# A change to a kernel

A Trainium2 kernel in raw Bass. Each change is traced through the code before it is run; then its result is given, and at the end why.

## The kernel

This version passes the check below. Parts that the changes do not touch are left out, as marked.

~~~python
from contextlib import ExitStack
import concourse.bass as bass
from concourse import mybir
F32 = mybir.dt.float32
BF16 = mybir.dt.bfloat16
I32 = mybir.dt.int32
ALU = mybir.AluOpType
ACT = mybir.ActivationFunctionType
AX = mybir.AxisListType.X
P = 128
D = 64
DE = 32
EJ = 4
EW = EJ * D
ER = 2 * EJ
EC = ER * D
EG = P * EJ
R = 16
RD = R * D
K = RD // P
STEP = P * R
# ... lines 22 to 29 left out
CUBIC0 = 20.35420036315918
SQUEEZE = 237.76480398581353
# ... lines 32 to 38 stand in the diff
PUTS_AHEAD = 18
LEAD = 3
# ... lines 41 to 46 stand in the diff
    def after(self, step, k=None):
        return step * self.incs + (self.incs if k is None else k)
    def part(self, eng, step, k):
        if step >= 0:
            eng.wait_ge(self.sem, step * self.incs + k)
    def done(self, eng, step):
        self.part(eng, step, self.incs)
class Slots:
    def __init__(self, sems, incs=16, before=0):
        self.sems, self.incs, self.before = sems, incs, before
    def of(self, step):
        return self.sems[(self.before + step) % len(self.sems)]
    def after(self, step):
        return ((self.before + step) // len(self.sems) + 1) * self.incs
    def done(self, eng, step):
        if step >= 0:
            eng.wait_ge(self.of(step), self.after(step))
    def all_done(self, eng, steps):
# ... lines 65 to 71 stand in the diff
    PT = (N - NS * STEP) // R
    NG = E // EG
    assert PT * R + NS * STEP == N and PT <= P and NG == NS and PT * EJ + NG * EG == E
    assert N < 1 << 20 and NS % 2 == 0
    S = NS + 1
    G = NG + 1
    PAIRS = NS // 2 + 1
    H1, H2 = 80, 96
    with ExitStack() as ctx:
        def sb(name, shape, dt=F32):
            return ctx.enter_context(nc.sbuf_tensor(name, shape, dt))
# ... lines 83 to 86 left out
        def stage(name, incs=1):
            return Stage(sem(name), incs)
        def slots(name, n, incs=16):
            return Slots([sem(f"{name}{q}") for q in range(n)], incs)
# ... lines 91 to 94 left out
        edge_agg = nc.dram_tensor("edge_agg", (G, P, EW), F32).ap()
        prev_row = nc.dram_tensor("prev_row", (E,), F32).ap()
        next_row = nc.dram_tensor("next_row", (E,), F32).ap()
        ident = sb("ident", [P, P])
# ... lines 99 to 109 left out
        wres2, wc1_node, wc1, wm2 = at["wres2"], at["wc1_node"], at["wc1"], at["wm2"][0:H1, :]
        wconv = at["wconv"][0:D + 1, :]
        wc2 = at["wc2"][0:H2 + 1, :]
        wm1, wm1_edge = at["wm1"], at["wm1_edge"]
        bres2, bm1, bm2, bc1, bc2 = at["bres2"], at["bm1"][0:H1, :], at["bm2"], at["bc1"][0:H2, :], at["bc2"]
# ... lines 115 to 123 left out
        xt = [sb(f"xt{q}", [P, RD]) for q in range(XS)]
        xc = [sb(f"xc{q}", [P, RD]) for q in range(CS)]
        sq = [sb(f"sq{q}", [P, RD]) for q in range(2)]
        hT = sb("hT", [P, RD])
        rT = [sb(f"rT{q}", [P, RD]) for q in range(2)]
        part = [sb(f"part{q}", [P, RD]) for q in range(4)]
# ... lines 130 to 135 stand in the diff
        rsum = sb("rsum", [P, 2 * S])
        rsq = sb("rsq", [P, S])
        stat = sb("stat", [P, 5, 2 * R + 2 * ER])
        flat = gout[1]
# ... lines 140 to 143 left out
        spare = cT[0][:, :, :].rearrange("p a n -> p (a n)")
        bias_rest = spare[0:D + 1, 0:2 * D].rearrange("p (i d) -> p i d", i=2)
        bias_part = spare[0:D + 1, 2 * D:5 * D].bitcast(BF16)[:, 0:3 * D].rearrange("p (i d) -> p i d", i=3)
# ... lines 147 to 159 stand in the diff
        mask = [same[0], same[1]] + [t_[:, q * EG:(q + 1) * EG] for t_ in (rb[0], rb[1], xc[0]) for q in range(2)]
        fillT = sums
        fill_b = sb("fill_b", [D + 1, 2 * D])
        attr = sb("attr", [P, EG])
        m1T, m2T = heT, xe[0:2]
# ... lines 165 to 172 stand in the diff
        gram_sum = sb("gram_sum", [P, 1])
        bnw = heT[0][:, :].rearrange("p (i d) -> p i d", d=D)
        W = [pb(f"banks{i}") for i in range(4)]
        def bank(i):
            return W[i // 2][:, (i % 2) * HALF:(i % 2 + 1) * HALF]
        bank_sum = bank(3)
# ... lines 179 to 186 left out
        s_b = sem("vector_bias_parts")
        s_put = sem("put_indices_ready")
        s_zero = sem("agg_rows_zeroed")
        s_bnd = sem("bn_vector")
# ... lines 191 to 205 left out
        X_st = slots("gathered_rows_stashed", GS)
        E_sm = slots("same_next_loaded", 2)
        E_ctr = stage("edge_centered", 2)
# ... lines 209 to 221 left out
        E_st = slots("edge_r_stored", 6)
        E_f = stage("agg_ready", 3)
        E_stat = stage("edge_stats_added")
        G_p = slots("agg_scattered", 4, 16 * EJ)
        G_a = slots("edge_agg_gathered", RS, 16 * EJ)
        Y_st = Slots(X_st.sems, before=G)
# ... lines 228 to 256 stand in the diff
        C_sq = stage("edge_x2_squared")
        C_ss = stage("edge_x2_squares_summed")
# ... lines 259 to 262 left out
        C_m1 = stage("message1_product")
# ... lines 264 to 268 left out
        C_cg = stage("edge_c_gelu")
        C_o = stage("pair_out_product")
# ... lines 271 to 277 stand in the diff
                return a[s * STEP:(s + 1) * STEP, :].rearrange("(p r) d -> p (r d)", r=R)
            return a[main:N, :].rearrange("(p r) d -> p (r d)", r=R)
        def nodes_of(s):
            return P if s < NS else PT
        def edges_of(g):
            return P if g < NG else PT
# ... lines 284 to 287 left out
        def is_step(s):
            return 0 <= s < S
        def is_group(g):
            return 0 <= g < G
        ROUNDS = LEAD + PAIRS + 2
        def node_pair(t_):
            if t_ < 0 or t_ in EDGES_ONLY:
                return [None, None]
            i = t_ - sum(1 for e in EDGES_ONLY if e < t_)
            return [s if is_step(s) else None for s in (2 * i, 2 * i + 1)]
        def edge_pair(t_):
            return 2 * (t_ - LEAD), 2 * (t_ - LEAD) + 1
        def gathered_by(us):
            n = (us - 12.0) / 11.8
# ... lines 302 to 309 stand in the diff
            return a.rearrange("p (r d) -> p r d", d=D)
        def side(a, k):
            return a.rearrange("p (j s d) -> p j s d", s=2, d=D)[:, :, k, :]
# ... lines 313 to 322 left out
        def _(sp):
            def load_x(s):
                A_ctr.done(sp, s - XS)
                p = nodes_of(s)
                sp.dma_start(xt[s % XS][0:p, :], dense_rows(x, s)).then_inc(A_x.of(s), 16)
# ... lines 328 to 357 left out
            def zero_rows(s):
                p = nodes_of(s)
                sp.dma_start(dense_rows(agg_rows, s), zero[0:p, :]).then_inc(s_zero, 16)
            stashed = 0
# ... lines 362 to 364 left out
            for t_ in range(ROUNDS):
# ... lines 366 to 368 left out
                stashed = stash_to(gathered_by(now))
# ... lines 370 to 380 left out
                if t_ >= LEAD:
                    stashed = stash_to(gathered_by(now + 9.0))
# ... lines 383 to 385 left out
                if t_ >= LEAD:
                    stashed = stash_to(gathered_by(now + 18.0))
            def load_rows(s):
                if s < XS:
                    sp.wait_ge(A_ctr.sem, A_ctr.after(S - 1))
# ... lines 391 to 399 stand in the diff
                    A_st.all_done(sp, S)
                elif s == 2:
                    sp.wait_ge(E_t.sem, E_t.after(G - 1))
                    sp.wait_ge(E_w.sem, E_w.after(G - 1))
                B_rb.done(sp, s - RB)
                p = nodes_of(s)
                sp.dma_start(blocks(rt[s % RB][:, :], p), blocks(r_rows[s], p)).then_inc(B_r.of(s), 16)
# ... lines 407 to 413 stand in the diff
                    E_st.all_done(sp, G)
# ... lines 415 to 422 stand in the diff
            def load_prev(g):
                C_ms.done(sp, g - MS)
# ... lines 425 to 433 stand in the diff
                    p = edges_of(g)
                    sp.wait_ge(G_a.of(g), G_a.after(g))
                    sp.dma_start(edge_agg[g][0:p, :], agg_ring[g % RS][0:p, :]).then_inc(Y_st.of(g), 16)
            stashed = 0
            for s in range(4):
                load_rows(s)
            for s in range(2):
# ... lines 441 to 467 stand in the diff
                a = 2 * i
# ... lines 469 to 479 stand in the diff
            C_put.all_done(sp, G)
        @block.gpsimd
        def _(pool):
            A = nc.gpsimd
            A.memset(ident[:, :], 0.0).then_inc(s_c, 1)
# ... lines 485 to 509 left out
            def put_agg(n):
                g = group_of(n)
                p = edges_of(g)
                G_p.done(pool, n - 4)
                pool.wait_ge(E_f.sem, E_f.after(n))
                waits_end()
                for j in range(EJ):
# ... lines 517 to 541 stand in the diff
                pool.wait_ge(C_fin.sem, C_fin.after(g))
                waits_end()
                for j in range(EJ):
                    scatter(out, idx_of(put_last, g, j, p), agg_of(g, p)[:, j * D:(j + 1) * D], C_put.of(g))
            for n in range(G):
# ... lines 547 to 549 left out
                if n == FIRST_PUT:
                    pool.wait_ge(s_put, 2)
                    pool.wait_ge(s_zero, 16 * S)
                if n > FIRST_PUT and (n - FIRST_PUT) % 3 == 0:
# ... lines 554 to 576 stand in the diff
                if g == last:
                    B_st.all_done(pool, S)
                due = min(g - 9, 2 * (g - last))
                while put < due:
# ... lines 581 to 586 left out
        def _(dve):
# ... lines 588 to 599 left out
            def in_stage(st, step):
                k = [0]
                def done(ins):
                    k[0] += 1
                    ins.then_inc(st.sem, 1)
                    st.part(dve, step, k[0])
# ... lines 606 to 611 left out
            def setup_weights():
                dve.wait_ge(s_w, 16)
                V.tensor_copy(bias_part[:, 0, :], bias_in).then_inc(s_b, 1)
                dve.wait_ge(s_b, 1)
                for i in range(2):
                    V.tensor_tensor(bias_rest[:, i, :], bias_rest[:, 0, :] if i else bias_in, bias_part[:, i, :],
                                    ALU.subtract).then_inc(s_b, 1)
                    dve.wait_ge(s_b, 2 + 2 * i)
                    V.tensor_copy(bias_part[:, i + 1, :], bias_rest[:, i, :]).then_inc(s_b, 1)
                    dve.wait_ge(s_b, 3 + 2 * i)
# ... lines 622 to 628 stand in the diff
                for k in range(2):
                    V.tensor_tensor(flat[0:FP, (3 + k) * FC:(4 + k) * FC], flat[0:FP, k * FC:(k + 1) * FC].bitcast(I32),
# ... lines 631 to 636 left out
                V.tensor_scalar(first[:, :], same_prev, -1.0, 1.0, ALU.mult, ALU.add).then_inc(s_v, 1)
                V.scalar_tensor_tensor(out=put_first[:, :], in0=same_prev, scalar=float(BEYOND), in1=dst_idx,
                                       op0=ALU.mult, op1=ALU.add).then_inc(s_put, 1)
                V.scalar_tensor_tensor(out=put_last[:, :], in0=same_next, scalar=float(BEYOND), in1=dst_idx,
                                       op0=ALU.mult, op1=ALU.add).then_inc(s_put, 1)
# ... lines 642 to 644 left out
            def sum_squares(total, squares, squared, step, st):
                squared.done(dve, step)
                V.tensor_reduce(total, rows(squares), AX, ALU.add).then_inc(st.sem, 1)
# ... lines 648 to 651 left out
            def subtract_mean(tile, source, total, st, step, k):
                V.tensor_reduce(total, rows(source), AX, ALU.add).then_inc(st.sem, 1)
                st.part(dve, step, k)
                V.scalar_tensor_tensor(out=rows(tile), in0=per_row(total), scalar=-1.0 / D, in1=rows(source),
                                       op0=ALU.mult, op1=ALU.add).then_inc(st.sem, 1)
            def relu_scale(tile, source, deviation, st):
                V.scalar_tensor_tensor(out=tile, in0=source, scalar=0.0, in1=per_row(deviation), op0=ALU.max,
                                       op1=ALU.mult).then_inc(st.sem, 1)
            def dstat(i, s, p):
                return stat[0:p, i, (s % 2) * R:(s % 2 + 1) * R]
# ... lines 662 to 676 left out
            def edge_score(n):
                p = edges_of(group_of(n))
                t_ = ec[n % 4][0:p, :]
# ... lines 680 to 758 left out
            def link(ins):
                c[0] += 1
                ins.then_inc(s_bnd, 1)
                dve.wait_ge(s_bnd, c[0])
            dve.wait_ge(A_relu.sem, A_relu.after(S - 1))
            dve.wait_ge(A_rsq.sem, A_rsq.after(S - 1))
# ... lines 765 to 791 left out
            def setup_fill():
# ... lines 793 to 796 left out
                dve.wait_ge(s_fill, 1)
# ... lines 798 to 848 stand in the diff
                dve.wait_ge(C_ft.sem, C_ft.after(g))
                dve.wait_ge(C_sm.of(g), C_sm.after(g))
                C_as.done(dve, g - 2)
                C_fs.done(dve, g - 1)
                carry = fillT[1 - g % 2][0:D, EG - 1:EG] if g else 0.0
                V.tensor_tensor_scan(fillT[g % 2][0:D, 0:c_], mask[g % MS][0:D, 0:c_], bank(0)[0:D, 0:c_], carry,
                                     ALU.mult, ALU.add).then_inc(C_fs.sem, 1)
# ... lines 856 to 861 left out
            def edge_h2(g):
                p = edges_of(g)
                t_ = ec[g % 4][0:p, :]
# ... lines 865 to 867 left out
                here = rows(agg_of(g, p))
                V.tensor_tensor(here, here, side(t_, 0), ALU.add).then_inc(C_h.sem, 1)
            def message_scan(g):
                c_ = edges_of(g) * EJ
                dve.wait_ge(C_g2.sem, C_g2.after(g))
                dve.wait_ge(C_sm.of(g), C_sm.after(g))
# ... lines 874 to 876 left out
                V.tensor_tensor_scan(pairT[g % 4][D:P, 0:c_], mask[g % MS][D:P, 0:c_], m2T[g % 2][D:P, 0:c_], carry,
                                     ALU.mult, ALU.add).then_inc(C_ms.sem, 1)
            def edge_final(g):
                p = edges_of(g)
                here = rows(agg_of(g, p))
# ... lines 882 to 889 left out
            for i in range(PAIRS + 3):
                a, b = 2 * i, 2 * i + 1
                pair = [g for g in (a, b) if is_group(g)]
# ... lines 893 to 920 left out
        def _(act):
            A = nc.scalar
            act.wait_ge(s_w, 16)
            def square(s, ready, summed, st):
                p = nodes_of(s)
                ready.done(act, s)
                summed.done(act, s - 2)
                A.activation(sq[s % 2][0:p, :], xc[s % CS][0:p, :], ACT.Square).then_inc(st.sem, 1)
# ... lines 929 to 1023 left out
                    copy_heT(b)
                    edge_exp(b)
# ... lines 1026 to 1088 stand in the diff
                act.wait_ge(C_t.sem, C_t.after(g))
                C_c.done(act, g - 4)
                C_ms.done(act, g - 3)
                if g == 0:
                    act.wait_ge(B_ss.sem, B_ss.after(S - 1))
                A.activation(pairT[g % 4][:, 0:c], bank(3)[:, 0:c], ACT.Copy).then_inc(C_tc.sem, 1)
            def copy_dst_x2(g):
# ... lines 1096 to 1106 stand in the diff
                C_ms.done(act, g - 2)
                if g == 0:
                    B_st.all_done(act, S)
                A.activation(m2T[g % 2][D:P, 0:c], bank(0)[D:P, 0:c], ACT.Gelu, bias=bm2[D:P, :])\
                 .then_inc(C_g2.sem, 1)
            def edge_gelu_c(g):
# ... lines 1113 to 1115 left out
                if g == 0:
                    act.wait_ge(B_rb.sem, B_rb.after(S - 1))
# ... lines 1118 to 1125 left out
            for i in range(PAIRS + 3):
# ... lines 1127 to 1131 left out
                    edge_gelu_c(u)
                if is_group(p):
                    edge_gelu1(p)
                if is_group(q):
                    copy_edge(q)
                if is_group(a):
                    edge_square(a, edges_of(a), C_f, C_ss, C_sq)
                    copy_dst_x2(a)
                if is_group(v):
                    edge_gelu_c(v)
# ... lines 1142 to 1154 left out
        def _(pe):
            T = nc.tensor
# ... lines 1157 to 1159 left out
            def transpose_h(s, b, to, st):
                p = nodes_of(s)
                for i in range(4):
                    c = (4 * b + i) * P
                    ins = T.transpose(to[:, c:c + p], xc[s % CS][0:p, c:c + P], ident[0:p, 0:p])
                ins.then_inc(st.sem, 1)
# ... lines 1166 to 1177 left out
            def transpose_weighted(n):
# ... lines 1179 to 1181 left out
                for j in range(EJ):
                    ins = T.transpose(bank(4 + n % 2)[0:D + 1, j * p:(j + 1) * p], weighted[n % 2][0:p, j, :],
                                      ident[0:p, 0:p])
                ins.then_inc(E_wt.sem, 1)
            def conv_product(n):
# ... lines 1187 to 1189 left out
                for j in range(EJ):
                    ins = T.matmul(bank(2 + 5 * (n % 2))[0:p, j * (D + 1):(j + 1) * (D + 1)], sums[n % 2][:, j * p:(j + 1) * p],
                                   wconv[:, :], start=(j == 0), stop=(j == EJ - 1))
                ins.then_inc(E_acc.sem, 1)
            def transpose_edges(n):
# ... lines 1195 to 1197 left out
                for j in range(EJ):
                    ins = T.transpose(bank(6)[:, j * P:j * P + p], ec[n % 4][0:p, j * P:(j + 1) * P], ident[0:p, 0:p])
                ins.then_inc(E_t.sem, 1)
            def edge_r_product(n):
# ... lines 1202 to 1208 left out
                T.matmul(bank(6)[0:p, :], ones16[:, 0:p], b_res, start=False, stop=True).then_inc(E_r.sem, 1)
            def edge_stats(n):
# ... lines 1211 to 1214 left out
                here, r_dst = agg_of(g, p), side(rr[n % 6][0:p, :], 0)
                T.matmul(bank_sum[:, 0:EW], ones[0:p, :], here, start=(n == 0), stop=False)
                for k in range(2):
                    two = here[:, k * P:(k + 1) * P]
                    T.matmul(bank_sum[:, EW:EW + P], two, r_dst[:, 2 * k:2 * k + 2, :], start=False, stop=False)
                    ins = T.matmul(bank_sum[:, EW + P:EW + 2 * P], two, two, start=False,
                                   stop=(n == G - 1 and k == 1))
                ins.then_inc(E_stat.sem, 1)
# ... lines 1223 to 1241 left out
                        conv_product(n - 2)
            pe.wait_ge(s_bnd, BN_PARTS)
# ... lines 1244 to 1264 stand in the diff
                if b:
                    pe.wait_ge(B_cg.sem, B_cg.after(s, 1))
# ... lines 1267 to 1294 stand in the diff
                if is_step(q):
                    transpose_h2(q, 0)
# ... lines 1297 to 1315 stand in the diff
            def sum_edges(g):
                p = edges_of(g)
                to = bank(1 + g % 2)[0:p, :]
                C_f.done(pe, g - 2)
                C_xd.done(pe, g - 2)
                if g == 0:
                    pe.wait_ge(B_ht.sem, B_ht.after(S - 1))
                    pe.wait_ge(s_fill, 6)
                pe.wait_ge(C_x.of(g), C_x.after(g))
                T.matmul(to, ident[0:p, 0:p], rr[g % 6][0:p, :], start=True, stop=False)
                pe.wait_ge(C_fs.sem, C_fs.after(g))
                for j in range(EJ):
                    ins = T.matmul(to[:, j * P:(j + 1) * P], fillT[g % 2][0:D + 1, j * p:(j + 1) * p], fill_b[:, :],
                                   start=False, stop=(j == EJ - 1))
                ins.then_inc(C_as.sem, 1)
            def transpose_pair(g):
# ... lines 1332 to 1334 left out
                if g == 0:
                    pe.wait_ge(B_ht.sem, B_ht.after(S - 1))
                for j in range(EJ):
                    ins = T.transpose(bank(3)[:, j * p:(j + 1) * p], ec[g % 4][0:p, j * P:(j + 1) * P], ident[0:p, 0:p])
                ins.then_inc(C_t.sem, 1)
            def message1(g):
                c = edges_of(g) * EJ
                k = (g % 4) * DE
                pe.wait_ge(C_ea.of(g), C_ea.after(g))
                C_g1.done(pe, g - 1)
                if g == 0:
                    pe.wait_ge(B_cg.sem, B_cg.after(S - 1))
                T.matmul(bank(5)[0:H1, 0:c], wm1_edge[k:k + DE, :], attr[k:k + DE, 0:c], start=True, stop=False)
                pe.wait_ge(C_tc.sem, C_tc.after(g))
                T.matmul(bank(5)[0:H1, 0:c], wm1[:, :], pairT[g % 4][:, 0:c], start=False, stop=True)\
                 .then_inc(C_m1.sem, 1)
# ... lines 1351 to 1362 left out
            def pair_out(k):
# ... lines 1364 to 1366 left out
                for g in range(2 * k, min(2 * k + 2, G)):
# ... lines 1368 to 1370 left out
                    ins = T.matmul(bank(6)[h:h + D, 0:c], wc2[0:H2, :], ecT[g % 2][0:H2, 0:c], start=True, stop=True)
                ins.then_inc(C_o.sem, 1)
            def pair_back(k):
# ... lines 1374 to 1379 left out
                for j in range(EJ):
                    ins = T.transpose(bank(7)[0:p, j * P:j * P + w], outT[k % 2][0:w, j * p:(j + 1) * p], ident[0:w, 0:w])
# ... lines 1382 to 1421 left out
BN_DONE = 29
# ... lines 1423 to 1451 left out
    return np.concatenate([out[name] for name, _ in PACKED], axis=1)
def edge_layout(src, dst):
    import numpy as np
    E = len(src)
    G = -(-E // EG)
# ... lines 1457 to 1460 left out
    idx = np.zeros((P, 4, G, EJ), np.int32)
    main = (G - 1) * EG
    idx[:, :, :G - 1] = four[:, :main].reshape(4, G - 1, EJ, P).transpose(3, 0, 1, 2)
    rest = four[:, main:E].reshape(4, EJ, -1)
# ... lines 1465 to 1470 stand in the diff
def kernel(**inputs):
    import numpy as np
    import concourse.bacc as bacc
# ... lines 1474 to 1479 stand in the diff
    for name, a in laid.items():
        a = np.ascontiguousarray(a)
# ... lines 1482 to 1487 left out
~~~

## The check

Each version is built for the chip and then run in the instruction-level simulator with its race detector on. The run must end, and the outputs must be finite and agree with the reference within bounds. A version can fail by a data race, a semaphore race, a deadlock, NaN or inf, wrong values, a read of memory that it has not written, or a refusal by the build. The simulator fills memory that was never written with NaN and refuses most reads of bytes that still belong to an earlier tile.

## Change 1, to the kernel above

~~~diff
--- before.py
+++ after.py
@@ -32,7 +32,8 @@
 NEWTON = 8
 XS = 6
 CS = 3
-RS = 4
+RS = 8
+HS = 5
 GS = 8
 XB = 8
 RB = 4
@@ -41,6 +42,7 @@
 FIRST_PUT = 30
 EDGES_ONLY = (9, 16, 23)
 MS = 8
+MI = 4
 class Stage:
     def __init__(self, sem, incs=1):
         self.sem, self.incs = sem, incs
@@ -65,7 +67,7 @@
         for s in range(max(0, steps - len(self.sems)), steps):
             self.done(eng, s)
 def program(nc, t, out):
-    x, eaT = t["x"], t["edge_attr_t"]
+    x, xT, eaT = t["x"], t["x_t"], t["edge_attr_t"]
     N = x.shape[0]
     E = eaT.shape[1]
     NS = N // STEP
@@ -130,6 +132,7 @@
         xb = xt + part[0:2]
         rt = rT + part[2:4]
         rb = [sb(f"rb{q}", [P, RD]) for q in range(2)]
+        cen = sb("cen", [P, P])
         cT = [sb(f"cT{b}", [H2 + 1, 2, HALF]) for b in range(2)]
         gout = [sb(f"gout{q}", [P, RD]) for q in range(2)]
         r_junk, zero = rb[0], rb[1]
@@ -147,13 +150,16 @@
         agg = sb("agg", [P, G * EW])
         xe = [part[q // 2][:, (q % 2) * EC:(q % 2 + 1) * EC] for q in range(4)]
         ec = [part[2 + q // 2][:, (q % 2) * EC:(q % 2 + 1) * EC] for q in range(4)]
-        esq = [sb(f"esq{q}", [P, EC]) for q in range(2)]
+        esq_pair = sb("esq_pair", [P, 2 * EC])
+        esq = [esq_pair[:, q * EC:(q + 1) * EC] for q in range(2)]
         rr = [sb(f"rr{q}", [P, EC]) for q in range(6)]
         prod = sb("prod", [P, EW])
         score = [sb(f"score{q}", [P, EJ]) for q in range(2)]
         weighted = [sb(f"weighted{q}", [P, EJ, D + 1]) for q in range(2)]
         sums = [sb(f"sums{q}", [D + 1, EG]) for q in range(2)]
-        heT = [sb(f"heT{q}", [P, EG]) for q in range(2)]
+        heT_pair = sb("heT_pair", [P, 2 * EG])
+        heT = [heT_pair[:, q * EG:(q + 1) * EG] for q in range(2)]
+        hx = [esq_pair, xc[0], xc[1], xc[2], heT_pair]
         inv = [sb(f"inv{q}", [P, EJ]) for q in range(2)]
         gram = sb("gram", [P, 2, P])
         same = [sb(f"same{q}", [P, EG]) for q in range(2)]
@@ -165,8 +171,11 @@
         ecT = [rT[0][:, q * EG:(q + 1) * EG] for q in range(2)]
         outT = [rT[1][:, q * EG:(q + 1) * EG] for q in range(2)]
         pairT = [sq[q // 2][:, (q % 2) * EG:(q % 2 + 1) * EG] for q in range(4)]
-        x_ring = [sb(f"x_ring{q}", [P, EC]) for q in range(2)] + [gout[0][:, 0:EC], gout[0][:, EC:2 * EC]] + xe
-        agg_ring = [sb(f"agg_ring{q}", [P, EW]) for q in range(RS)]
+        x_own = [sb(f"x_ring{q}", [P, EC]) for q in range(2)]
+        x_ring = x_own + [gout[0][:, 0:EC], gout[0][:, EC:2 * EC]] + xe
+        agg_in = [sb(f"agg_in{q}", [P, EW]) for q in range(MI)]
+        agg_ring = [sb(f"agg_ring{q}", [P, EW]) for q in range(RS // 2)] + \
+                   [t_[:, k * EW:(k + 1) * EW] for t_ in x_own for k in range(2)]
         bncol = sb("bncol", [P, 2])
         bnz = sb("bnz", [P, 2, D])
         bne = sb("bne", [P, D])
@@ -228,29 +237,29 @@
         B_x = Slots(A_x.sems, before=S)
         B_r = slots("r_loaded", RB)
         B_rb = stage("r_normed")
-        B_rt = stage("r_transposed")
-        B_f = stage("x2_centered", 3)
+        B_f = stage("x2_made")
+        B_cen = stage("x2_centered")
         B_sq = stage("x2_squared")
         B_ss = stage("x2_squares_summed")
         B_inv = stage("x2_deviations_inverted", NEWTON + 1)
         B_h = stage("h2_ready")
-        B_y = stage("h2_added_to_x2")
         B_t = stage("h2_transposed", 2)
         B_ht = stage("h2T_copied", 2)
         B_c = stage("c_product", 2)
         B_cg = stage("c_gelu", 2)
         B_o = stage("out_product", 2)
         B_og = stage("out_gelu", 2)
+        B_bk = stage("x2_and_out_rows_summed")
         B_fin = stage("final_row_ready")
         B_st = slots("final_rows_stored", XB)
         C_ld = Slots(E_st.sems, before=G)
-        C_ga = slots("gathered_agg_added", 4)
+        C_ga = slots("gathered_agg_loaded", MI)
         C_x = slots("edge_x_added", 4)
         C_ea = slots("edge_attr_loaded", 4)
         C_sm = slots("same_prev_loaded", MS)
         C_ft = stage("agg_transposed")
         C_fs = stage("agg_filled")
-        C_ra = stage("edge_r_scaled")
+        C_ra = stage("edge_r_scaled", 2)
         C_as = stage("edge_x2_summed")
         C_xd = stage("dst_x2_copied")
         C_f = stage("edge_x2_centered", 2)
@@ -271,7 +280,7 @@
         C_og = stage("pair_out_gelu")
         C_bt = stage("pair_out_transposed")
         C_fin = stage("dst_final_ready")
-        C_put = slots("final_rows_scattered", 4, 16 * EJ)
+        C_put = Slots(G_p.sems, 16 * EJ, before=G)
         main = NS * STEP
         def dense_rows(a, s):
             if s < NS:
@@ -302,8 +311,8 @@
             return max(0, min(G, int(n if n < FIRST_PUT else FIRST_PUT + 0.87 * (n - FIRST_PUT))))
         def round_start(t_):
             return 11.6 * min(t_, LEAD) + 24.6 * max(t_ - LEAD, 0)
-        def agg_groups(s):
-            return PUTS_AHEAD + s + 1 + (s + 1) // 6
+        def agg_gathered(i):
+            return max(0, min(G, 3 * i - 30))
         def blocks(a, p):
             return a if p == P else a.rearrange("f (k n) -> f k n", n=P)[:, :, 0:p]
         def rows(a):
@@ -391,9 +400,8 @@
                 elif s == XS:
                     sp.wait_ge(E_ctr.sem, E_ctr.after(G - 1))
                     X_st.all_done(sp, G)
-                B_st.done(sp, s - XB)
-                p = nodes_of(s)
-                sp.dma_start(xb[s % XB][0:p, :], dense_rows(x, s)).then_inc(B_x.of(s), 16)
+                B_bk.done(sp, s - XB)
+                sp.dma_start(xb[s % XB][:, :], xT[s]).then_inc(B_x.of(s), 16)
             def load_r(s):
                 if s == 0:
                     sp.wait_ge(A_rsq.sem, A_rsq.after(S - 1))
@@ -407,7 +415,7 @@
             def store_final(s):
                 sp.wait_ge(B_fin.sem, B_fin.after(s))
                 p = nodes_of(s)
-                sp.dma_start(dense_rows(out, s), xb[s % XB][0:p, :]).then_inc(B_st.of(s), 16)
+                sp.dma_start(dense_rows(out, s), hx[s % HS][0:p, :]).then_inc(B_st.of(s), 16)
             def load_edges(g):
                 C_as.done(sp, g - 6)
                 if g < 6:
@@ -415,8 +423,12 @@
                     sp.wait_ge(E_stat.sem, E_stat.after(G - 1))
                 p = edges_of(g)
                 sp.dma_start(rr[g % 6][0:p, :], edge_r[g][0:p, :]).then_inc(C_ld.of(g), 16)
+            def load_agg(g):
+                C_ra.part(sp, g - MI, 1)
+                p = edges_of(g)
+                sp.wait_ge(Y_st.of(g), Y_st.after(g))
+                sp.dma_start(agg_in[g % MI][0:p, :], edge_agg[g][0:p, :]).then_inc(C_ga.of(g), 16)
             def load_attr(g):
-                C_m1.done(sp, g - 4)
                 c = edges_of(g) * EJ
                 q = (g % 4) * DE
                 sp.dma_start(attr[q:q + DE, 0:c], eaT[:, g * EG:g * EG + c]).then_inc(C_ea.of(g), 16)
@@ -425,9 +437,9 @@
                 if g < 2:
                     sp.wait_ge(E_scan.sem, E_scan.after(G - 1))
                 elif g < MS:
-                    sp.wait_ge(B_rt.sem, B_rt.after(S - 1))
-                    sp.wait_ge(B_t.sem, B_t.after(S - 1))
-                    sp.wait_ge(B_y.sem, B_y.after(S - 1))
+                    B_f.done(sp, S - 1)
+                    if g >= MS - 2:
+                        B_st.all_done(sp, S)
                 load_same(mask[g % MS], prev_row, g, g, 0, P, C_sm)
             def stash_agg(g0, g1):
                 for g in range(g0, g1):
@@ -441,27 +453,28 @@
                 load_r(s)
             for s in range(4, XB):
                 load_rows(s)
-            for s in range(2, RB):
+            for s in range(2, RB + 2):
                 load_r(s)
             for i in range(PAIRS + 2):
                 a = 2 * i
-                for s in (a + RB, a + RB + 1):
+                for s in (a + RB + 2, a + RB + 3):
                     if is_step(s):
                         load_r(s)
+                for s in (a + 4, a + 5):
+                    if s >= XB and is_step(s):
+                        load_rows(s)
                 if i == PAIRS - 1:
                     for g in range(2):
                         load_prev(g)
                     for g in range(6):
                         if g < 4:
                             load_attr(g)
+                            load_agg(g)
                         load_edges(g)
-                for s in (a - 3, a - 2):
+                for s in (a - 4, a - 3):
                     if is_step(s):
                         store_final(s)
-                for s in (a - 5 + XB, a - 4 + XB):
-                    if s >= XB and is_step(s):
-                        load_rows(s)
-                due = min(G, max(stashed, agg_groups(min(a - 2, S - 1)) - G))
+                due = max(stashed, agg_gathered(i))
                 stash_agg(stashed, due)
                 stashed = due
             for i in range(PAIRS + 1):
@@ -469,11 +482,11 @@
                 if i == 0:
                     for g in range(2, 4):
                         load_prev(g)
-                for g, do in ((a + 6, load_edges), (a + 7, load_edges), (a + 4, load_prev), (a + 5, load_prev),
-                              (a + 4, load_attr), (a + 5, load_attr)):
+                for g, do in ((a + 4, load_agg), (a + 6, load_edges), (a + 5, load_agg), (a + 7, load_edges),
+                              (a + 4, load_prev), (a + 5, load_prev)):
                     if is_group(g):
                         do(g)
-                due = max(stashed, min(G, agg_groups(S - 1) - G + a + 3))
+                due = max(stashed, min(G, agg_gathered(PAIRS + 1) + a + 2))
                 stash_agg(stashed, due)
                 stashed = due
             B_st.all_done(sp, S)
@@ -517,25 +530,16 @@
                     scatter(agg_rows, idx_of(put_first, g, j, p), agg_of(g, p)[:, j * D:(j + 1) * D], G_p.of(n))
             def gather_agg(g):
                 p = edges_of(g)
+                if g == RS // 2:
+                    X_st.all_done(pool, G)
                 Y_st.done(pool, g - RS)
                 waits_end()
                 for j in range(EJ):
                     gather(agg_ring[g % RS][0:p, j * D:(j + 1) * D], agg_rows, idx_of(src_idx, g, j, p), G_a.of(g))
-            def add_agg(g):
-                p = edges_of(g)
-                pool.wait_ge(C_ld.of(g), C_ld.after(g))
-                pool.wait_ge(Y_st.of(g), Y_st.after(g))
-                A.dma_start(side(rr[g % 6][0:p, :], 1), rows(edge_agg[g][0:p, :]), accum_op=ALU.add)\
-                 .then_inc(C_ga.of(g), 16)
             def add_x(g):
                 p = edges_of(g)
                 C_ra.done(pool, g)
                 A.dma_start(rr[g % 6][0:p, :], edge_x[g][0:p, :], accum_op=ALU.add).then_inc(C_x.of(g), 16)
-            def add_h2(s):
-                p = nodes_of(s)
-                pool.wait_ge(B_h.sem, B_h.after(s))
-                here = xb[s % XB][0:p, :]
-                A.tensor_tensor(here, here, xc[s % CS][0:p, :], ALU.add).then_inc(B_y.sem, 1)
             def put_final(g):
                 p = edges_of(g)
                 C_put.done(pool, g - 4)
@@ -554,23 +558,16 @@
                     put_agg((n - FIRST_PUT) // 3 - 1)
             for n in range((G - 1 - FIRST_PUT) // 3, PUTS_AHEAD):
                 put_agg(n)
-            for s in range(S):
-                add_h2(s)
-                for n in range(agg_groups(s - 1), agg_groups(s)):
-                    if is_group(n):
-                        put_agg(n)
-                    if n == G:
-                        G_p.all_done(pool, G)
-                    if is_group(n - G):
-                        gather_agg(n - G)
-            ahead = agg_groups(S - 1) - G
+            for n in range(PUTS_AHEAD, G):
+                put_agg(n)
+            G_p.all_done(pool, G)
+            ahead = G - 6
             last = G - ahead
+            E_ctr.done(pool, G - 1)
+            for g in range(ahead):
+                gather_agg(g)
             put = 0
-            for g in range(2):
-                add_agg(g)
             for g in range(G):
-                if is_group(g + 2):
-                    add_agg(g + 2)
                 add_x(g)
                 if is_group(g + ahead):
                     gather_agg(g + ahead)
@@ -622,7 +619,13 @@
                 for i in range(3):
                     V.tensor_copy(bias16[32 * i:32 * i + 1, :, :],
                                   cols(bias_part[32 * i:32 * i + 1, i, :], K)).then_inc(s_b, 1)
+                V.memset(cen[:, :], 0.0).then_inc(s_b, 1)
+                dve.wait_ge(s_b, 9)
+                for q in range(2):
+                    V.memset(cen[q * D:q * D + D, q * D:q * D + D], -1.0 / D).then_inc(s_b, 1)
+                dve.wait_ge(s_b, 11)
                 dve.wait_ge(s_c, 2)
+                V.tensor_tensor(cen[:, :], cen[:, :], ident[:, :], ALU.add).then_inc(s_b, 1)
                 V.tensor_tensor(fold[:, :], ident[:, 0:D], ident[:, D:P], ALU.add).then_inc(s_b, 1)
             def setup_same():
                 dve.wait_ge(s_flat, 16)
@@ -798,51 +801,49 @@
                 V.tensor_tensor(fill_b[0:D, 0:D], ident[0:D, 0:D], bn[0:D, 0, :], ALU.mult).then_inc(s_fill, 1)
                 for k in range(2):
                     V.tensor_copy(fill_b[D:D + 1, k * D:(k + 1) * D], bn[D:D + 1, 1, :]).then_inc(s_fill, 1)
-            def x2_center(s):
-                p = nodes_of(s)
-                here = xb[s % XB][0:p, :]
+            def make_x2(s):
+                p = nodes_of(s)
+                here = blocks(xb[s % XB][:, :], p)
                 dve.wait_ge(B_x.of(s), B_x.after(s))
-                dve.wait_ge(B_rt.sem, B_rt.after(s))
-                V.tensor_tensor(here, W[0][0:p, :], here, ALU.add).then_inc(B_f.sem, 1)
-                dve.wait_ge(B_f.sem, B_f.after(s, 1))
-                B_t.done(dve, s - CS)
-                B_y.done(dve, s - CS)
-                B_sq.done(dve, s - 2)
-                subtract_mean(xc[s % CS][0:p, :], here, dstat(0, s, p), B_f, s, 2)
+                dve.wait_ge(B_rb.sem, B_rb.after(s))
+                V.tensor_tensor(here, here, blocks(rb[s % 2][:, :], p), ALU.add).then_inc(B_f.sem, 1)
+            def scale_h2(s):
+                p = nodes_of(s)
+                B_st.done(dve, s - HS)
+                relu_scale(rows(hx[s % HS][0:p, :]), rows(W[s % 2][0:p, :]), dstat(3, s, p), B_h)
             def final_rows(s):
                 p = nodes_of(s)
-                here = xb[s % XB][0:p, :]
-                dve.wait_ge(B_og.sem, B_og.after(s))
-                dve.wait_ge(B_y.sem, B_y.after(s))
-                V.tensor_tensor(here, here, gout[s % 2][0:p, :], ALU.add).then_inc(B_fin.sem, 1)
+                here = hx[s % HS][0:p, :]
+                dve.wait_ge(B_bk.sem, B_bk.after(s))
+                V.tensor_tensor(here, W[s % 2][0:p, :], here, ALU.add).then_inc(B_fin.sem, 1)
+            X_st.all_done(dve, G)
+            make_x2(0)
+            make_x2(1)
             for i in range(PAIRS + 2):
                 a, b = 2 * i, 2 * i + 1
                 pair = [s for s in (a, b) if is_step(s)]
-                if a in pair:
-                    x2_center(a)
-                if is_step(a - 3):
-                    final_rows(a - 3)
-                if b in pair:
-                    x2_center(b)
-                if a in pair:
-                    p = nodes_of(a)
-                    sum_squares(dstat(1, a, p), sq[0][0:p, :], B_sq, a, B_ss)
-                if b in pair:
-                    sum_squares(dstat(1, b, P), sq[1][:, :], B_sq, b, B_ss)
-                if is_step(a - 2):
-                    final_rows(a - 2)
+                for s in (a, b):
+                    if is_step(s - 4):
+                        final_rows(s - 4)
+                    if is_step(s + 2):
+                        make_x2(s + 2)
+                for s in pair:
+                    p = nodes_of(s)
+                    sum_squares(dstat(1, s, p), sq[s % 2][0:p, :], B_sq, s, B_ss)
                 if pair:
                     invert(i, nodes_of(pair[-1]), 0, R * len(pair), B_inv, B_ss, pair[-1])
                 for s in pair:
-                    p = nodes_of(s)
-                    t_ = rows(xc[s % CS][0:p, :])
-                    relu_scale(t_, t_, dstat(3, s, p), B_h)
+                    scale_h2(s)
                 if i == 1:
                     setup_fill()
             def scale_r(g):
                 p = edges_of(g)
                 here = rows(rr[g % 6][0:p, :])
+                to = side(rr[g % 6][0:p, :], 1)
+                dve.wait_ge(C_ld.of(g), C_ld.after(g))
                 dve.wait_ge(C_ga.of(g), C_ga.after(g))
+                V.tensor_tensor(to, to, rows(agg_in[g % MI][0:p, :]), ALU.add).then_inc(C_ra.sem, 1)
+                dve.wait_ge(C_ra.sem, C_ra.after(g, 1))
                 V.tensor_tensor(here, here, cols(bn[0:p, 0, :], ER), ALU.mult).then_inc(C_ra.sem, 1)
             def fill_scan(g):
                 c_ = edges_of(g) * EJ
@@ -1026,63 +1027,70 @@
             def norm_r(s):
                 p = nodes_of(s)
                 act.wait_ge(B_r.of(s), B_r.after(s))
-                B_rt.done(act, s - 2)
+                B_f.done(act, s - 2)
                 if s < 2:
                     act.wait_ge(A_rsq.sem, A_rsq.after(S - 1))
                     act.wait_ge(s_zero, 16 * S)
                 A.activation(blocks(rb[s % 2][:, :], p), blocks(rt[s % RB][:, :], p), ACT.Identity,
                              bias=bn2[:, 1:2], scale=bn2[:, 0:1]).then_inc(B_rb.sem, 1)
+            def square_x2(s):
+                p = nodes_of(s)
+                act.wait_ge(B_cen.sem, B_cen.after(s))
+                B_ss.done(act, s - 2)
+                A.activation(sq[s % 2][0:p, :], W[s % 2][0:p, :], ACT.Square).then_inc(B_sq.sem, 1)
             def gelu_c(s, b):
                 p = nodes_of(s)
                 act.wait_ge(B_c.sem, B_c.after(s, b + 1))
                 B_o.part(act, s - 1, b + 1)
-                A.activation(blocks(cT[b][0:H2, 0, :], p), blocks(bank(4)[0:H2, :], p), ACT.Gelu, bias=bc1[:, :])
-                A.activation(blocks(cT[b][0:H2, 1, :], p), blocks(bank(5)[0:H2, :], p), ACT.Gelu, bias=bc1[:, :])\
+                A.activation(blocks(cT[b][0:H2, 0, :], p), blocks(bank(5)[0:H2, :], p), ACT.Gelu, bias=bc1[:, :])
+                A.activation(blocks(cT[b][0:H2, 1, :], p), blocks(bank(6)[0:H2, :], p), ACT.Gelu, bias=bc1[:, :])\
                  .then_inc(B_cg.sem, 1)
             def gelu_out(s, b):
                 p = nodes_of(s)
                 c = slice(b * HALF, (b + 1) * HALF)
                 act.wait_ge(B_o.sem, B_o.after(s, b + 1))
-                B_fin.done(act, s - 2)
-                A.activation(gout[s % 2][0:p, c], bank(6 + b)[0:p, :], ACT.Gelu).then_inc(B_og.sem, 1)
+                B_bk.done(act, s - 2)
+                A.activation(blocks(gout[s % 2][:, c], p), blocks(bank(7), p), ACT.Gelu, bias=bc2[:, :])\
+                 .then_inc(B_og.sem, 1)
             def copy_h2T(s, b):
                 p = nodes_of(s)
                 c = slice(b * HALF, (b + 1) * HALF)
                 act.wait_ge(B_t.sem, B_t.after(s, b + 1))
                 B_c.part(act, s - 1, b + 1)
-                A.activation(blocks(hT[:, c], p), blocks(W[1][:, c], p), ACT.Copy).then_inc(B_ht.sem, 1)
+                A.activation(blocks(hT[:, c], p), blocks(bank(4), p), ACT.Copy).then_inc(B_ht.sem, 1)
             act.wait_ge(s_bnd, BN_DONE)
-            norm_r(0)
-            norm_r(1)
+            for s in range(4):
+                norm_r(s)
             for i in range(PAIRS + 1):
                 a, b = 2 * i, 2 * i + 1
                 p, q = a - 2, a - 1
                 if is_step(p):
                     copy_h2T(p, 0)
-                    copy_h2T(p, 1)
                     gelu_c(p, 0)
                 if is_step(a):
-                    square(a, B_f, B_ss, B_sq)
+                    square_x2(a)
+                if is_step(p):
+                    copy_h2T(p, 1)
+                if is_step(b):
+                    square_x2(b)
                 if is_step(p):
                     gelu_c(p, 1)
-                if is_step(a + 2):
-                    norm_r(a + 2)
+                if is_step(a + 4):
+                    norm_r(a + 4)
                 if is_step(p):
                     gelu_out(p, 0)
                 if is_step(q):
                     copy_h2T(q, 0)
-                if is_step(b):
-                    square(b, B_f, B_ss, B_sq)
                 if is_step(p):
                     gelu_out(p, 1)
                 if is_step(q):
+                    gelu_c(q, 0)
                     copy_h2T(q, 1)
-                    gelu_c(q, 0)
-                    gelu_c(q, 1)
-                if is_step(b + 2):
-                    norm_r(b + 2)
+                if is_step(b + 4):
+                    norm_r(b + 4)
                 if is_step(q):
                     gelu_out(q, 0)
+                    gelu_c(q, 1)
                     gelu_out(q, 1)
             def copy_edge(g):
                 c = edges_of(g) * EJ
@@ -1096,11 +1104,18 @@
                 p = edges_of(g)
                 act.wait_ge(C_f.sem, C_f.after(g))
                 A.activation(rows(agg_of(g, p)), side(bank(1 + g % 2)[0:p, :], 0), ACT.Copy).then_inc(C_xd.sem, 1)
+            def load_attr(g):
+                C_m1.done(act, g - 4)
+                c = edges_of(g) * EJ
+                q = (g % 4) * DE
+                A.dma_start(attr[q:q + DE, 0:c], eaT[:, g * EG:g * EG + c]).then_inc(C_ea.of(g), 16)
             def edge_gelu1(g):
                 c = edges_of(g) * EJ
                 act.wait_ge(C_m1.sem, C_m1.after(g))
                 C_m2.done(act, g - 2)
                 A.activation(m1T[g % 2][0:H1, 0:c], bank(5)[0:H1, 0:c], ACT.Gelu, bias=bm1[:, :]).then_inc(C_g1.sem, 1)
+                if is_group(g + 4):
+                    load_attr(g + 4)
             def edge_gelu2(g):
                 c = edges_of(g) * EJ
                 act.wait_ge(C_m2.sem, C_m2.after(g))
@@ -1244,21 +1259,29 @@
             pe.wait_ge(E_scan.sem, E_scan.after(G - 1))
             T.matmul(bank(4)[:, 0:P], ones[:, :], bnz[:, :, :].rearrange("p a d -> p (a d)"),
                      start=True, stop=True).then_inc(s_bnp, 1)
-            def transpose_r(s):
-                p = nodes_of(s)
-                pe.wait_ge(B_rb.sem, B_rb.after(s))
-                B_f.part(pe, s - 1, 1)
+            def center_x2(s):
+                p = nodes_of(s)
+                pe.wait_ge(B_f.sem, B_f.after(s))
+                if s < 4:
+                    B_h.done(pe, s - 2)
+                B_fin.done(pe, s - 4)
                 if s == 0:
                     pe.wait_ge(A_relu.sem, A_relu.after(S - 1))
                 for k in range(K):
-                    ins = T.transpose(W[0][0:p, k * P:(k + 1) * P], rb[s % 2][:, k * P:k * P + p], ident[:, :])
-                ins.then_inc(B_rt.sem, 1)
+                    ins = T.matmul(W[s % 2][0:p, k * P:(k + 1) * P], xb[s % XB][:, k * P:k * P + p], cen[:, :],
+                                   start=(k % 4 == 0), stop=(k % 4 == 3))
+                ins.then_inc(B_cen.sem, 1)
             def transpose_h2(s, b):
+                p = nodes_of(s)
                 pe.wait_ge(B_h.sem, B_h.after(s))
-                B_ht.part(pe, s - 1, b + 1)
-                if s == 0:
-                    pe.wait_ge(s_bnd, BN_DONE)
-                transpose_h(s, b, W[1], B_t)
+                if b:
+                    pe.wait_ge(B_ht.sem, B_ht.after(s, 1))
+                else:
+                    B_ht.done(pe, s - 1)
+                for i in range(4):
+                    c = (4 * b + i) * P
+                    ins = T.transpose(bank(4)[:, i * P:i * P + p], hx[s % HS][0:p, c:c + P], ident[0:p, 0:p])
+                ins.then_inc(B_t.sem, 1)
             def c_product(s, b):
                 p = nodes_of(s)
                 pe.wait_ge(B_ht.sem, B_ht.after(s, b + 1))
@@ -1267,28 +1290,49 @@
                 else:
                     B_cg.done(pe, s - 1)
                 for i in range(2):
-                    ins = T.matmul(blocks(bank(4 + i)[0:H2, :], p), wc1_node[i * D:i * D + D, :],
+                    ins = T.matmul(blocks(bank(5 + i)[0:H2, :], p), wc1_node[i * D:i * D + D, :],
                                    blocks(hT[i * D:i * D + D, b * HALF:(b + 1) * HALF], p), start=True, stop=True)
                 ins.then_inc(B_c.sem, 1)
             def out_product(s, b):
                 p = nodes_of(s)
-                to = bank(6 + b)
                 pe.wait_ge(B_cg.sem, B_cg.after(s, b + 1))
-                B_og.part(pe, s - 1, b + 1)
-                for i in range(8):
-                    ins = T.matmul(to[0:p, i * D:i * D + D], cT[b][:, i % 2, (i // 2) * P:(i // 2) * P + p],
-                                   wc2[:, :], start=(i == 0), stop=(i == 7))
+                if b:
+                    pe.wait_ge(B_og.sem, B_og.after(s, 1))
+                else:
+                    B_og.done(pe, s - 1)
+                for i in range(2):
+                    ins = T.matmul(blocks(bank(7)[i * D:i * D + D, :], p), wc2[0:H2, :], blocks(cT[b][0:H2, i, :], p),
+                                   start=True, stop=True)
                 ins.then_inc(B_o.sem, 1)
-            transpose_r(0)
-            for i in range(PAIRS + 1):
+            def sum_back(s):
+                p = nodes_of(s)
+                if is_step(s + 2):
+                    pe.wait_ge(B_h.sem, B_h.after(s + 2))
+                else:
+                    B_fin.done(pe, s - 2)
+                B_og.done(pe, s)
+                for k in range(K):
+                    to = W[s % 2][0:p, k * P:(k + 1) * P]
+                    T.matmul(to, xb[s % XB][:, k * P:k * P + p], ident[:, :], start=(k % 4 == 0), stop=False)
+                    ins = T.matmul(to, gout[s % 2][:, k * P:k * P + p], ident[:, :], start=False, stop=(k % 4 == 3))
+                ins.then_inc(B_bk.sem, 1)
+            for i in range(PAIRS + 2):
                 a, b = 2 * i, 2 * i + 1
                 p, q = a - 2, a - 1
+                if is_step(a - 4):
+                    sum_back(a - 4)
                 if is_step(p):
                     transpose_h2(p, 0)
+                if is_step(b - 4):
+                    sum_back(b - 4)
+                if is_step(p):
+                    c_product(p, 0)
+                if is_step(a):
+                    center_x2(a)
+                if is_step(p):
                     transpose_h2(p, 1)
-                    c_product(p, 0)
                 if is_step(b):
-                    transpose_r(b)
+                    center_x2(b)
                 if is_step(p):
                     c_product(p, 1)
                     out_product(p, 0)
@@ -1297,19 +1341,16 @@
                 if is_step(p):
                     out_product(p, 1)
                 if is_step(q):
+                    c_product(q, 0)
                     transpose_h2(q, 1)
-                    c_product(q, 0)
-                if is_step(a + 2):
-                    transpose_r(a + 2)
-                if is_step(q):
+                    out_product(q, 0)
                     c_product(q, 1)
-                    out_product(q, 0)
                     out_product(q, 1)
             def fill_transpose(g):
                 p = edges_of(g)
                 C_fs.done(pe, g - 1)
                 if g == 0:
-                    pe.wait_ge(B_f.sem, B_f.after(S - 1, 1))
+                    B_fin.done(pe, S - 1)
                 for j in range(EJ):
                     ins = T.transpose(bank(0)[0:D, j * p:(j + 1) * p], agg_of(g, p)[:, j * D:(j + 1) * D], ident[0:p, 0:p])
                 ins.then_inc(C_ft.sem, 1)
@@ -1465,6 +1506,15 @@
     idx[:rest.shape[2], :, G - 1] = rest.transpose(2, 0, 1)
     windows = np.stack([pad[k:E + k].reshape(FP, FC) for k in range(3)], axis=1)
     return idx.reshape(P, 4, G * EJ), windows
+def feature_major(x):
+    import numpy as np
+    N = len(x)
+    NS = N // STEP
+    tiles = np.zeros((NS + 1, P, K, 2, D), np.float32)
+    tiles[:NS] = x[:NS * STEP].reshape(NS, P, K, 2, D)
+    rest = x[NS * STEP:].reshape(-1, K, 2, D)
+    tiles[NS, :len(rest)] = rest
+    return tiles.transpose(0, 3, 4, 2, 1).reshape(NS + 1, P, RD)
 _INS = ["x", "src", "dst", "edge_attr_32", "L0_gnn_W_conv", "L0_gnn_b_conv", "L0_gnn_W_res", "L0_gnn_b_res",
         "L0_gnn_gamma", "L0_gnn_beta", "L1_gnn_W_m1", "L1_gnn_b_m1", "L1_gnn_W_m2", "L1_gnn_b_m2",
         "L1_gnn_W_c1", "L1_gnn_b_c1", "L1_gnn_W_c2", "L1_gnn_b_c2"]
@@ -1474,6 +1524,7 @@
     from concourse.bass_utils import run_bass_kernel_spmd as run
     nc = bacc.Bacc("TRN2", target_bir_lowering=False, num_devices=1)
     laid = {"x": np.asarray(inputs["x"]), "edge_attr_t": np.asarray(inputs["edge_attr_32"]).T}
+    laid["x_t"] = feature_major(np.asarray(inputs["x"]))
     laid["weights"] = packed_weights({name: np.asarray(inputs[name]) for name in _INS[4:]})
     laid["edge_idx"], laid["dst_windows"] = edge_layout(np.asarray(inputs["src"]), np.asarray(inputs["dst"]))
     arrays, aps = {}, {}
~~~

### Trace

1. The diff in order.
- Constants: `RS` 4 to 8, new `HS = 5`, `MI = 4`; new input `x_t`.
- Buffers: new `cen`, `esq_pair`, `heT_pair`, `agg_in`. `hx = [esq_pair, xc[0], xc[1], xc[2], heT_pair]`. `agg_ring` gains the halves of the two `x_own` tiles.
- Semaphores: `B_rt` and `B_y` go; `B_cen` and `B_bk` come; `B_f` is 1 per step, `C_ra` 2 per group; `C_put` reuses `G_p.sems`.
- SP: `load_rows` reads `xT[s]`; `store_final` reads `hx[s % HS]`; `load_agg` is new; stash pacing is `agg_gathered`.
- Pool: `add_agg` and `add_h2` go; gathers are regrouped around `ahead = G - 6`.
- DVE: `cen` set-up, `make_x2`, `scale_h2`, `final_rows`, a two-part `scale_r`.
- ACT: `square_x2` from PSUM, banks 4 to 7 reassigned, `load_attr` from group 4 on moved here.
- PE: `center_x2`, `sum_back`, new order, `fill_transpose(0)` now waits for `B_fin`.
- Host: `feature_major`.

2. `feature_major` and `cen`. Tiles are (step, node p, K, 2, D), transposed to (step, 2·D, K, p), so `xb[f, k*128+p]` holds feature f of block k, node p. `center_x2` uses that block as lhsT against `cen`, giving rows [p, 128]. `cen` is the identity less 1/D in two 64×64 blocks, which subtracts the row mean. Its counts: `s_b` reaches 5 after the splits, 8 after three `bias16` copies, 9 after the memset, 11 after two more, matching the waits 9 and 11. The lines that wait on `s_b` elsewhere are left out.

3. PSUM accumulation. `center_x2` has `start=(k % 4 == 0)`; `W[s % 2]` is two banks of four 128-column blocks, so each bank's first matmul starts, and later blocks overwrite columns whose bits are clear. `sum_back` starts with the x2 block at k%4 == 0, then adds `gout` on the same columns. One open group per bank. The values add up.

4. Reuse of W. Does `center_x2(4)` overwrite W[0] early? `B_fin.done(pe, s - 4)` waits for `final_rows(0)`, which followed `sum_back(0)`. `sum_back(0)` waits for `B_h(2)`, and `scale_h2(2)` is the last reader of the centred step 2. Closed.

5. Banks 4 to 7. Bank 4: `transpose_h2(s,1)` waits `B_ht.after(s, 1)`, and the next step waits `B_ht.done(s-1)`. Banks 5 and 6 rest on `B_cg`. Bank 7 halves rest on `B_og.after(s, 1)` and `B_og.done(s-1)`. For i = 1, PE and ACT orders match: copy(0,0), gelu_c(0,0), square(2), copy(0,1), square(3), gelu_c(0,1). No cycle there.

6. `xb` reuse. `load_rows(8)` waits `B_bk(0)`, after the last read of xb[0]. `make_x2(8)` comes at DVE trip i = 3, and the load is issued at SP trip i = 2. Closed.

7. `agg_ring` in `x_own`. Could gather 4 land in a tile still being stashed? `if g == RS // 2: X_st.all_done(pool, G)` waits first. `Y_st` shares those semaphores, but SP issues no `Y_st` store before its own `X_st.all_done` in `load_rows(6)`, so no Y increment can meet an X wait. `gout[0]` is covered by `X_st.all_done(dve, G)` ahead of `make_x2(0)`.

8. `C_put` on `G_p.sems`: `before=G`, 64 per step, and Pool has passed `G_p.all_done(pool, G)` before the first put. Closed.

9. Reuse of `hx` inside phase B. `scale_h2(s)` waits `B_st.done(dve, s - HS)`, so slot s%5 is free. At the last s = S-1 this covers stores up to S-6. The stores S-5 to S-1, one in each of the five `hx` tiles, are not waited for by DVE.

10. Who writes those tiles next? `xc[0]` is masks 6 and 7, guarded by `if g >= MS - 2: B_st.all_done(sp, S)`. `heT_pair` is `m1T = heT`, written by `edge_gelu1`:
`act.wait_ge(C_m1.sem, C_m1.after(g))`, `C_m2.done(act, g - 2)`, then `A.activation(m1T[g % 2][0:H1, 0:c], ...)`. For g = 0 the second wait is empty. Does `C_m1(0)` imply that the `heT_pair` store has landed? Its chain:
- `message1(0)` waits `C_ea`, `B_cg(S-1)` and `C_tc(0)`.
- `copy_edge(0)` waits `C_t(0)`, `B_ss(S-1)`.
- `sum_edges(0)` waits `C_x(0)`, `s_fill`, `B_ht`, `C_fs(0)`.
- `fill_scan(0)` needs `C_ft(0)` and `C_sm(0)`; `fill_transpose(0)` waits `B_fin(S-1)`.
- `add_x(0)` needs `C_ra(0)`, from `C_ld(0)` and `C_ga(0)`.
`B_fin` says the row is ready, not stored. Nothing printed here waits for `B_st`.

11. Other `B_st` waits: Pool at `g == last`, which is 6; SP in `load_prev(6)`; ACT in `edge_gelu2(0)`, which needs `C_m2(0)` and so follows `edge_gelu1(0)`. All come after the write. Nor do the group 0 loads help: the `C_ld(0)`, `C_ga(0)` and `C_sm(0)` loads are issued at trip i = PAIRS-1 before that trip's `store_final`. So nothing among these `B_st` waits orders ACT's write to `heT[0]` after the SP store that reads `heT_pair`.

12. The same question for `esq_pair`: `edge_square(0, ..., C_f, C_ss, C_sq)` has its body left out, but `esq` is the edge square buffer, and its passed waits are `C_f` and `C_ss`. No printed line brings in `B_st`. Formerly final stores read `xb`, and `m2T` in part[0:2] explained the wait in `edge_gelu2`; `esq` and `heT` needed none. A wait in omitted lines cannot be wholly excluded.

13. Stash pacing. `agg_gathered(PAIRS + 1)` is 3(PAIRS+1) - 30, or 1.5·NS - 24. Gather g ≥ G-6 follows `add_x(g - G + 6)`. `add_x(4)` needs `load_agg(4)`, which SP issues only after that stash. If the count reaches G-1, SP waits on `G_a` of a gather behind `add_x(4)`: a cycle. That needs NS ≥ 48 (due 48, G = 49). NS is not printed, so this is possible, not certain. Groups 0 to 3 run before such a stop.

14. Weighing. The likeliest fault is an unordered pair: SP's final-row store reading `heT_pair` or `esq_pair` against ACT's first phase-C writes. For `esq_pair` it is met at group 0, ahead of the possible SP and Pool cycle at group 4. The forecast is a data race, with deadlock as the next candidate.

Verdict before the run: it fails with a data race (chance of passing: 14 in 100).

### Result

The version failed with a data race.

~~~text
RaceCondition: Single-core race (core 0)
WRITE(esq_pair) without proper synchronization with prior op READ(esq_pair) that updates final_rows_stored5 to 96, but this WRITE only waited on final_rows_stored5 >= 80. The prior op is SDMA packets on HWDGE queue of SP (qSPDynamicHW) engines 0,1,2,3,4,5,6,7,8,9,10,11,12,13,14,15 (#400 on engine 0).
Prior Instruction I-832 :  SP DMACopy wait:S[final_row_ready]>=46 out=[dt.float32@out_0_set+5898240:[[1024, 128], [1, 1024]]] in=[dt.float32@esq_pair_set:[[1024, 128], [1, 1024]]] queue=qSPDynamicHW mode=Copy oob_is_err=True cce_op=AluOpType.bypass single_packet=False ant_dge_precooked=True  update:S[final_rows_stored5]+=16
Current Instruction I-11094 : ACT Activation wait:S[edge_x2_centered]>=2 out=[dt.float32@esq_pair_set:[[1024, 128], [1, 512]]] in=[dt.float32@part2_set:[[1024, 128], [1, 512]], 0, 1, 0] func=ActivationFunctionType.Square  update:S[edge_x2_squared]++1
~~~

## Trying a fix

Steps 9 to 12 found it: the SP store behind `final_row_ready` 46 reads `esq_pair` (step 45, slot 0) and needs `final_rows_stored5` at 96, while ACT's Square has only 80 behind it. Step 14's cycle needs closing too: full step 45 gives NS of at least 46.

~~~diff
--- before.py
+++ after.py
@@ -313,5 +313,5 @@
             return 11.6 * min(t_, LEAD) + 24.6 * max(t_ - LEAD, 0)
         def agg_gathered(i):
-            return max(0, min(G, 3 * i - 30))
+            return max(0, min(G - 6, 3 * i - 30))
         def blocks(a, p):
             return a if p == P else a.rearrange("f (k n) -> f k n", n=P)[:, :, 0:p]
@@ -1093,4 +1093,5 @@
                     gelu_c(q, 1)
                     gelu_out(q, 1)
+            B_st.all_done(act, S)
             def copy_edge(g):
                 c = edges_of(g) * EJ
~~~

ACT now passes every final store before its first edge write, covering both `esq_pair` and `heT_pair`. The new wait cannot block the stores: with the stash count capped at G - 6, SP needs only gathers that precede `add_x(0)`, and ACT has finished the node steps. The second SP loop then reaches G - 4, G - 2 and G behind the matching loads. Left-out phase-C writes, or another race hidden by the first, remain the risk. Chance of passing: 77 in 100.

The patched version passed the check.

The run confirms the two edits together; neither was tested alone, and the patched version was not run on a chip. The `B_st` wait cures the race but adds order: it also holds `copy_edge(0)` and gives up overlap with the stores in `xc`. At the first writes of `esq_pair` and `heT_pair`, a wait only for the last step whose store reads that tile would be narrower. The cycle that the fix calls step 14's is worked out in step 13, and whether NS of 46 has a cycle is unproved.

## Why change 1 failed

The rule is that a compute engine may rewrite a tile read by a DMA only once that read is known complete; the Trainium skill's DMA page gives the DMA's completion semaphore, at its full count, as the ordering a kernel author has. `B_fin` says only that the row is ready. Before change 1 the stores read `xb`, while `esq` and `heT` were separate tiles, which needed no such wait. A chip could store squares in place of output rows.

The stash cap has its own rule: SP must not wait for a gather that Pool issues behind an `add_x` whose loads SP has yet to issue.

The trace in hindsight. The trace's forecast was right. Steps 9 to 12 decided it. Step 12 rested on the omitted body of `edge_square`; the message settles it. The `heT_pair` case of step 10 is not named; the patched version guards it as well.

Step 13 is false in "Groups 0 to 3 run before such a stop": `load_prev(2)` and `load_prev(3)` are issued after that stash, so only groups 0 and 1 can finish their fill. "That needs NS ≥ 48" holds for the cycle behind `add_x(4)`, but does not rule out another at a smaller NS: at NS = 46 the last stash of the first SP loop needs `add_x(3)`, and DVE's order is left out.

NS is even and S is 46 to 50, so NS is 46 or 48. At 48 the printed lines close the cycle; at 46 it stays open, and no run showed it. The patched version caps the first loop's stash at `G - 6`, which needs no `add_x` and removes it. Step 11's "All come after the write" is unproved for `heT`, because the waits of SP and Pool are not ordered against ACT's write.

To carry over. When a change makes DMA stores read from tiles that a later phase rewrites, check that the first write of each such tile is ordered, by the writer's own wait or through another engine's, after the full count of the completion semaphore for the last store that reads it, not merely after the semaphore that says the row is ready. A DMA that rewrites the tile needs the same order, except within one ring, where a later packet's write comes after an earlier packet's read.
